# A change to a kernel

A Trainium2 kernel in raw Bass. Each change is traced through the code before it is run; then its result is given, and at the end why.

## The kernel

This version passes the check below. Parts that the changes do not touch are left out, as marked.

~~~python
import math
from contextlib import ExitStack
import concourse.bass as bass
from concourse import mybir
P = 128
ALU = mybir.AluOpType
ACT = mybir.ActivationFunctionType
F32 = mybir.dt.float32
F32R = mybir.dt.float32r
I32 = mybir.dt.int32
AX_X = mybir.AxisListType.X
HEAD_DIM = 32
HEADS_PER_GROUP = P // HEAD_DIM
TOK = 512
SUB = TOK // P
EPS = 1e-5
MASK_BIAS = -10000.0
class Memory:
    def __init__(self, nc, stack, phase):
        self.nc, self.stack, self.phase, self.sems = nc, stack, phase, []
# ... lines 21 to 24 left out
    def sbuf(self, name, shape, dtype=F32):
        return self.stack.enter_context(self.nc.sbuf_tensor(f"{self.phase}_{name}", shape, dtype))
    def psum(self, name, shape):
        return self.stack.enter_context(self.nc.psum_tensor(f"{self.phase}_{name}", shape, F32))
    def sem(self, name):
        self.sems.append(self.nc.alloc_semaphore(f"{self.phase}_{name}"))
        return self.sems[-1]
def wait_alone(eng, sem, value, passed):
    eng.wait_ge(sem, value)
    eng.sem_inc(passed, 1)
# ... lines 35 to 39 left out
def make_identity(nc, pool, identity, ident_done):
    nc.gpsimd.memset(identity[:], 0.0).then_inc(ident_done, 1)
    pool.wait_ge(ident_done, 1)
    nc.gpsimd.affine_select(out=identity[:], in_=identity[:], compare_op=ALU.not_equal, fill=1.0, base=0,
                            pattern=[[-1, P]], channel_multiplier=1).then_inc(ident_done, 1)
# ... lines 45 to 66 left out
        identity = m.sbuf("identity", [P, P])
# ... lines 68 to 90 left out
        turned = m.psum("turned", [P, n_turned, TOK])
# ... lines 92 to 96 left out
        ident_done = m.sem("ident_done")
        waits_passed = m.sem("waits_passed")
# ... lines 99 to 435 left out
    second = first = 0
# ... lines 437 to 440 left out
    sum_ready = {}
# ... lines 442 to 463 left out
        start, _, what = min(ready, key=lambda choice: choice[1]) if ready else min(choices)
# ... lines 465 to 489 left out
def attention_phase(nc, name, q_t, k_t, v, out, keys, tiles_per_stage, mask_rows=None):
    tokens = q_t.shape[2]
    batches = k_t.shape[2] // keys
    features = q_t.shape[1]
    groups_per_batch = features // P
    r_tiles = tiles_per_stage
    span = r_tiles * TOK
    stages_per_group = tokens // batches // span
    groups = batches * groups_per_batch
    stages = groups * stages_per_group
    heads = HEADS_PER_GROUP
    scale = 1.0 / math.sqrt(HEAD_DIM)
    masked = mask_rows is not None
    base = 3 * HEAD_DIM
    score_rows = base + (2 if masked else 0)
    exp_rows = score_rows + 2
    long = keys >= TOK
    n_k = -(-keys // P)
# ... lines 508 to 514 left out
        items = [(a, s, k0) for a in range(heads) for s in range(r_tiles * SUB) for k0 in range(0, keys, TOK)]
    else:
        items = [(a, s, 0) for a in range(heads) for s in range(0, r_tiles * SUB, 2)]
    parts = 1 if long else 2
    ring = 3 if long else 2
    n_items = len(items)
    per_head = n_items // heads
    n_reads = n_items + 1
    n_max = heads * r_tiles * SUB
    n_turned = n_max if n_max <= 32 else P
    p_slots = 8 if long else 4
# ... lines 526 to 530 left out
    n_sums = len(sum_ends)
    pool_ops = []
    for n, (a, b) in enumerate(sum_ends):
        pool_ops += [("pair", p) for p in range(a, b + 1)] + [("sum", n)] * (b > a)
    pair_slots = 4
# ... lines 536 to 546 left out
        at = 2 * sum_ends[p][1] + sum_lag
# ... lines 548 to 556 left out
    at = schedule.index(("first", n_parts - 1, 1))
    for _ in range(2):
# ... lines 559 to 564 left out
        at, (what, n, of) = schedule.index(after), job
# ... lines 566 to 573 left out
        last_sum = [job for job in schedule if job[0] == "add_up" and job[1] == (r + 1) * sums_per_tile - 1][0]
        of = last_sum[2]
# ... lines 576 to 583 left out
    tail += [(what, r, 0) for r in range(r_tiles) for what in ("take_weighted", "take_total", "divide")
             if (what, r, -1) in schedule]
# ... lines 586 to 589 left out
        what, number, of = job
# ... lines 591 to 600 left out
            if what == "second" and number == heads * (steps - n_k + tiles[-1]) + heads - 1:
                traffic.append((n, "k", j, of))
            if what == "weigh" and number == steps - n_k + tiles[-1]:
# ... lines 604 to 606 left out
    with ExitStack() as stack:
        m = Memory(nc, stack, name)
        k_move = m.sbuf("k_move", [P, heads, keys], F32R)
        k_hold = m.sbuf("k_hold", [P, heads, keys], F32R)
        q_hold = m.sbuf("q_hold", [P, heads, span], F32R)
        q_move = m.sbuf("q_move", [P, 2, heads, span], F32R)
        v_sb = m.sbuf("v_sb", [P, n_k, P])
        expo = m.sbuf("expo", [P, p_slots, heads, TOK])
        pair_sum = m.sbuf("pair_sum", [P, pair_slots, heads, TOK])
        ones = m.sbuf("ones", [P, HEAD_DIM])
        identity = m.sbuf("identity", [P, P])
        part_max = m.sbuf("part_max", [P, n_max, keys // TOK]) if long else None
        row_max = m.sbuf("row_max", [P, n_turned])
        max_high = m.sbuf("max_high", [n_max, P], F32R)
        max_low = m.sbuf("max_low", [n_max, P], F32R)
        sums = m.sbuf("sums", [P, TOK])
        inverse = m.sbuf("inverse", [P, TOK])
        unscaled = m.sbuf("unscaled", [P, TOK])
        mean = m.sbuf("mean", [P, 2, TOK])
        first = m.psum("first", [P, ring, TOK])
        second = m.psum("second", [P, ring, TOK])
        weighted = m.psum("weighted", [P, n_acc, TOK])
        total = m.psum("total", [P, n_acc, TOK])
        ident_done = m.sem("ident_done")
        first_constants = m.sem("first_constants")
        second_constants = m.sem("second_constants")
        k_move_loaded = [m.sem(f"k_move_loaded{h}") for h in range(len(head_sets))]
        k_hold_loaded = [m.sem(f"k_hold_loaded{j}") for j in range(len(sets))]
        v_loaded = [m.sem(f"v_loaded{j}") for j in range(len(sets))]
        q_hold_loaded = [m.sem(f"q_hold_loaded{h}") for h in range(len(head_sets))]
        q_move_loaded = m.sem("q_move_loaded")
        max_loaded = m.sem("max_loaded")
        first_done = m.sem("first_done")
        first_read = m.sem("first_read")
        row_max_done = m.sem("row_max_done")
        turned = m.sem("turned")
        max_high_done = m.sem("max_high_done")
        second_done = m.sem("second_done")
        exp_done = m.sem("exp_done")
        pool_done = m.sem("pool_done")
        weighted_done = m.sem("weighted_done")
        total_done = m.sem("total_done")
        sums_read = m.sem("sums_read")
        weighted_read = m.sem("weighted_read")
        inverse_done = m.sem("inverse_done")
        mean_done = m.sem("mean_done")
        out_stored = [m.sem(f"out_stored{u}") for u in range(2)]
        waits_passed = m.sem("waits_passed")
        def ge(eng, sem, value, alone=False):
            if isinstance(value, int) and value <= 0:
                return
            if alone and not isinstance(value, int):
                wait_alone(eng, sem, value, waits_passed)
            else:
                eng.wait_ge(sem, value)
        k_count = 16 * (3 + masked)
        n_constants = 2 + masked
        with nc.Block() as block:
            @block.sync
            def _(sp):
                def stacked(dst, src, parts, rows, cols, sem):
                    for j, part in enumerate(parts):
                        sp.dma_start(dst[j * HEAD_DIM:(j + 1) * HEAD_DIM].bitcast(F32),
                                     src[part, rows, cols].rearrange("(a d) t -> d a t", d=HEAD_DIM)).then_inc(sem, 16)
                def group_of(g):
                    return g // groups_per_batch, g % groups_per_batch
                def mask_of(b, n_heads, k0, n):
                    return mask_rows[b, :, k0:k0 + n].unsqueeze(1).to_broadcast([2, n_heads, n])
                def load_k_move(g, h):
                    b, group = group_of(g)
                    a, n = head_sets[h][0], len(head_sets[h])
                    stacked(k_move[:, a:a + n], k_t, (0, 0, 1), bass.ds(group * P + a * HEAD_DIM, n * HEAD_DIM),
                            bass.ds(b * keys, keys), k_move_loaded[h])
                    if masked:
                        sp.dma_start(k_move[base:base + 2, a:a + n].bitcast(F32), mask_of(b, n, 0, keys)).then_inc(
                            k_move_loaded[h], 16)
                def load_k_hold(g, j):
                    b, group = group_of(g)
                    k0, n = sets[j][0] * width, len(sets[j]) * width
                    stacked(k_hold[:, :, k0:k0 + n], k_t, (0, 0, 1), bass.ds(group * P, P),
                            bass.ds(b * keys + k0, n), k_hold_loaded[j])
                    if masked:
                        sp.dma_start(k_hold[base:base + 2, :, k0:k0 + n].bitcast(F32), mask_of(b, heads, k0, n)).then_inc(
                            k_hold_loaded[j], 16)
                def load_v(g, j):
                    b, group = group_of(g)
                    k0, n = sets[j][0], len(sets[j])
                    sp.dma_start(v_sb[0:width, k0:k0 + n],
                                 v[bass.ds(b * keys + k0 * width, n * width), bass.ds(group * P, P)]
                                 .rearrange("(k p) d -> p k d", p=width)).then_inc(v_loaded[j], 16)
                def query_slice(i, r=0, n=span):
                    b, group = group_of(i // stages_per_group)
                    return group, bass.ds(b * (tokens // batches) + (i % stages_per_group) * span + r * TOK, n)
                def load_q_hold(i, h):
                    group, cols = query_slice(i)
                    a, n = head_sets[h][0], len(head_sets[h])
                    stacked(q_hold[:, a:a + n], q_t, (0, 1, 0), bass.ds(group * P + a * HEAD_DIM, n * HEAD_DIM), cols,
                            q_hold_loaded[h])
                def load_q_move(i):
                    group, cols = query_slice(i)
                    stacked(q_move[:, i % 2], q_t, (0, 1, 0), bass.ds(group * P, P), cols, q_move_loaded)
                def load_max(i):
                    ge(sp, first_read, n_reads * (i + 1), alone=True)
                    for row, src in ((score_rows, max_high), (score_rows + 1, max_low)):
                        sp.dma_start(q_move[row:row + 1, i % 2].rearrange("o a (s t) -> o (a s) t", t=P).bitcast(F32),
                                     src[:].bitcast(F32)).then_inc(max_loaded, 16)
                def store_out(i, r):
                    n = i * r_tiles + r
                    ge(sp, mean_done, n + 1, alone=True)
                    group, cols = query_slice(i, r, TOK)
                    sp.dma_start(out[bass.ds(group * P, P), cols], mean[:, r % n_acc]).then_inc(out_stored[r % n_acc], 16)
                def stage(i, g, qt):
# ... lines 719 to 723 left out
                    after = (i + 2) // stages_per_group if isinstance(i, int) or stages_per_group == 1 else g + 1
# ... lines 725 to 778 left out
            def _(pool):
# ... lines 780 to 786 left out
                def add_pairs(i):
# ... lines 788 to 805 left out
            def _(pe):
                def first_pass(i, part):
                    n, half = part // parts, part % parts
                    a, s, k0 = items[n]
# ... lines 810 to 815 left out
                    if long:
                        mm = nc.tensor.matmul(first[:, n % ring],
# ... lines 818 to 820 left out
                    else:
                        mm = nc.tensor.matmul(first[:, n % ring, half * keys:(half + 1) * keys],
# ... lines 823 to 826 left out
                def turn_max(i):
                    ge(pe, row_max_done, i + 1)
                    nc.tensor.transpose(first[0:n_turned, 0, 0:P], row_max[:], identity[:]).then_inc(turned, 1)
                def second_pass(i, n):
# ... lines 831 to 839 left out
                    held = n - ring if n >= ring else (heads * steps - 1 - n) // ring * ring + n - heads * steps
# ... lines 841 to 844 left out
                def weigh(i, t):
# ... lines 846 to 853 left out
                    for a in range(heads):
                        cols = slice(a * HEAD_DIM, (a + 1) * HEAD_DIM)
                        mm = nc.tensor.matmul(weighted[cols, r % n_acc], v_sb[0:width, k, cols],
                                              expo[0:width, t % p_slots, a], start=k == 0, stop=k == n_k - 1)
                    mm.then_inc(weighted_done, 1)
                def add_up(i, p):
                    r, k = p // sums_per_tile, p % sums_per_tile
                    a, b = sum_ends[p]
                    op = pool_ops.index(("sum", p) if b > a else ("pair", a))
                    slot = a % pair_slots
                    if k == 0:
                        ge(pe, sums_read, i * r_tiles + r - n_acc + 1)
                    ge(pe, pool_done, len(pool_ops) * i + op + 1)
                    for a in range(heads):
                        cols = slice(a * HEAD_DIM, (a + 1) * HEAD_DIM)
                        mm = nc.tensor.matmul(total[cols, r % n_acc], ones[0:width], pair_sum[0:width, slot, a],
                                              start=k == 0, stop=k == sums_per_tile - 1)
                    mm.then_inc(total_done, 1)
# ... lines 872 to 901 left out
            def _(act):
                def exponential(i, n):
                    t, a = n // heads, n % heads
                    if a == 0:
                        ge(act, weighted_done, steps * i + t - p_slots + 1)
                        if t % 2 == 0:
                            last = (t - p_slots) // 2 % (r_tiles * pairs)
                            ge(act, pool_done,
                               len(pool_ops) * (i - (t < p_slots)) + pool_ops.index(("pair", last)) + 1)
                    ge(act, second_done, heads * steps * i + n + 1)
                    nc.scalar.activation(expo[0:width, t % p_slots, a], second[0:width, n % ring], ACT.Exp,
                                         scale=scale).then_inc(exp_done, 1)
                def take_weighted(i, r):
                    n = i * r_tiles + r
                    ge(act, weighted_done, steps * i + n_k * (r + 1))
                    ge(act, mean_done, n)
                    nc.scalar.activation(unscaled[:], weighted[:, r % n_acc], ACT.Copy).then_inc(weighted_read, 1)
# ... lines 919 to 938 left out
            def _(dve):
                if masked:
                    nc.vector.memset(q_hold[base:base + 2].bitcast(F32), 1.0).then_inc(first_constants, 1)
                nc.vector.memset(row_max[:], 0.0).then_inc(first_constants, 1)
                nc.vector.memset(ones[:], 1.0).then_inc(first_constants, 1)
                dve.wait_ge(first_constants, n_constants)
                def maxima(i, n):
                    a, s, k0 = items[n]
                    ge(dve, first_done, n_items * i + n + 1)
                    if long:
# ... lines 949 to 951 left out
                        nc.vector.tensor_reduce(part_max[:, a * r_tiles * SUB + s, k:k + 1], first[:, n % ring],
                                                AX_X, ALU.max).then_inc(first_read, 1)
                    else:
                        if n == 0:
                            ge(dve, turned, i)
                        at = a * r_tiles * SUB + s
                        nc.vector.tensor_reduce(
                            row_max[:, at:at + 2], first[:, n % ring, 0:2 * keys].rearrange("p (s k) -> p s k", k=keys),
                            AX_X, ALU.max).then_inc(first_read if n < n_items - 1 else row_max_done, 1)
                def split_max(i):
                    if long:
                        ge(dve, first_read, n_reads * i + n_items)
                        ge(dve, turned, i)
                        nc.vector.tensor_reduce(row_max[:, 0:n_max], part_max[:], AX_X, ALU.max).then_inc(row_max_done, 1)
                    ge(dve, max_loaded, 32 * i)
                    ge(dve, turned, i + 1)
                    nc.vector.tensor_copy(max_high[:], first[0:n_max, 0, 0:P]).then_inc(max_high_done, 1)
                    ge(dve, max_high_done, i + 1)
                    nc.vector.tensor_tensor(max_low[:], first[0:n_max, 0, 0:P], max_high[:].bitcast(F32),
                                            ALU.subtract).then_inc(first_read, 1 if long else 2)
                def divide(i, r, part):
                    n = i * r_tiles + r
                    if part < 2:
                        ge(dve, sums_read, n + 1)
                        ge(dve, mean_done, n)
                        cols = slice(part * (TOK // 2), (part + 1) * (TOK // 2))
                        nc.vector.reciprocal(inverse[:, cols], sums[:, cols]).then_inc(inverse_done, 1)
                    else:
                        u = r % n_acc
                        ge(dve, inverse_done, 2 * (n + 1))
                        ge(dve, weighted_read, n + 1)
                        ge(dve, out_stored[u], 16 * (i * (r_tiles // n_acc) + r // n_acc))
                        nc.vector.tensor_tensor(mean[:, u], unscaled[:], inverse[:], ALU.mult).then_inc(mean_done, 1)
                def stage(i, with_last, with_next):
                    pending = []
                    for what, n, of in schedule:
                        if of == -1 and not with_last or of == 1 and not with_next:
                            continue
                        if what == "first" and n % parts == parts - 1:
                            maxima(i + 1, n // parts)
                        elif what == "turn":
                            split_max(i + 1)
                        elif what == "divide":
                            pending += [(i + of, n, part) for part in range(3)]
                        if pending and (what == "second" and n % 2 == 1 or not with_next):
                            divide(*pending.pop(0))
                    for job in pending:
                        divide(*job)
                for n in range(n_items):
                    maxima(0, n)
                split_max(0)
                stage(0, False, True)
                with dve.Fori(1, stages - 1) as i:
                    stage(i, True, True)
                stage(stages - 1, True, False)
                for what, n, _ in tail:
# ... lines 1008 to 1013 stand in the diff
    chunks = dim // P
    pieces = next(n for n in range(-(-keys // P), keys) if keys % n == 0)
    piece = keys // pieces
    assert keys <= TOK
    with ExitStack() as stack:
        m = Memory(nc, stack, "context")
        raw = m.sbuf("raw", [P, 2, chunks, dim])
        w_high = m.sbuf("w_high", [P, 2, chunks, dim], F32R)
        w_low = m.sbuf("w_low", [P, 2, chunks, dim], F32R)
        c_raw = m.sbuf("c_raw", [P, chunks, keys])
        c_high = m.sbuf("c_high", [P, chunks, keys], F32R)
        c_low = m.sbuf("c_low", [P, chunks, keys], F32R)
        k_high = m.sbuf("k_high", [P, chunks, keys], F32R)
        k_low = m.sbuf("k_low", [P, chunks, keys], F32R)
        v_sb = m.sbuf("v_sb", [P, pieces, dim])
        mask_raw = m.sbuf("mask_raw", [batches, batch_keys], I32)
        bias = m.sbuf("bias", [batches, batch_keys])
        bias_high = m.sbuf("bias_high", [batches, batch_keys], F32R)
        bias_low = m.sbuf("bias_low", [batches, batch_keys], F32R)
        result = m.psum("result", [P, 4 + pieces, TOK])
# ... lines 1034 to 1043 left out
        with nc.Block() as block:
            @block.sync
            def _(sp):
# ... lines 1047 to 1051 left out
                for part, src in ((0, bias_high), (1, bias_low)):
                    sp.dma_start(mask_rows[:, part], src[:].bitcast(F32)).then_inc(stored, 16)
                for g in range(chunks):
                    sp.wait_ge(result_ready, g + 1)
                    for part, src in ((0, k_high), (1, k_low)):
                        sp.dma_start(k_t[part, g * P:(g + 1) * P, :], src[:, g].bitcast(F32)).then_inc(stored, 16)
                for n in range(pieces):
                    sp.wait_ge(result_ready, chunks + n + 1)
                    sp.dma_start(v[n * piece:(n + 1) * piece, :], v_sb[0:piece, n]).then_inc(stored, 16)
                sp.wait_ge(stored, 16 * (2 + 2 * chunks + pieces))
            @block.scalar
            def _(act):
                act.wait_ge(c_loaded, 16)
                nc.scalar.activation(c_high[:], c_raw[:], ACT.Copy).then_inc(high_done, 1)
                for k in range(2):
                    act.wait_ge(w_loaded[k], 16)
                    nc.scalar.activation(w_high[:, k], raw[:, k], ACT.Copy).then_inc(high_done, 1)
                for g in range(chunks):
                    act.wait_ge(product_done, g + 1)
                    nc.scalar.activation(k_high[:, g], result[:, g, 0:keys], ACT.Copy).then_inc(k_high_done, 1)
            @block.vector
            def _(dve):
                dve.wait_ge(high_done, 1)
                nc.vector.tensor_tensor(c_low[:], c_raw[:], c_high[:].bitcast(F32), ALU.subtract).then_inc(split_done, 1)
                for k in range(2):
                    dve.wait_ge(high_done, k + 2)
                    nc.vector.tensor_tensor(w_low[:, k], raw[:, k], w_high[:, k].bitcast(F32),
                                            ALU.subtract).then_inc(split_done, 1)
# ... lines 1080 to 1096 left out
            def _(pe):
                pe.wait_ge(split_done, 2)
                for g in range(chunks):
                    for c in range(chunks):
                        cols = slice(g * P, (g + 1) * P)
                        mm = product(nc, result[:, g, 0:keys], (w_high[:, 0, c, cols], w_low[:, 0, c, cols]),
# ... lines 1103 to 1105 left out
                for n in range(pieces):
                    for c in range(chunks):
                        cols = slice(n * piece, (n + 1) * piece)
                        mm = product(nc, result[0:piece, chunks + n], (c_high[:, c, cols], c_low[:, c, cols]),
                                     (w_high[:, 1, c], w_low[:, 1, c]), c == 0, c == chunks - 1)
                    mm.then_inc(product_done, 1)
def mlp_phase(nc, x_in, xn, w1, b1, w2, b2, out):
# ... lines 1113 to 1119 left out
    ring = 4
    slots = 2
    with ExitStack() as stack:
# ... lines 1123 to 1152 left out
        waits_passed = m.sem("waits_passed")
# ... lines 1154 to 1164 left out
        with nc.Block() as block:
            @block.sync
            def _(sp):
# ... lines 1168 to 1175 left out
                def load_set(k):
# ... lines 1177 to 1179 left out
                    if k % 2 == 0:
                        src = w1.rearrange("(c p) n -> p c n", p=P)[:, :, j * per_set * P:(j + 1) * per_set * P]
                    else:
                        src = w2.rearrange("(k p) n -> p k n", p=P)[:, j * per_set:(j + 1) * per_set]
# ... lines 1184 to 1206 left out
            def _(pe):
                def first_product(t, u, j):
# ... lines 1209 to 1214 left out
                    cols = slice(j % per_set * P, (j % per_set + 1) * P)
                    for c in range(chunks):
                        mm = product(nc, hidden_sum[:, j % ring],
# ... lines 1218 to 1220 left out
                def second_product(t, j):
# ... lines 1222 to 1224 left out
                    for s in range(SUB):
                        if j == 0 and not (isinstance(t, int) and t == 0):
                            pe.wait_ge(out_done, SUB * (t - 1) + s + 1)
                        cols = slice(s * P, (s + 1) * P)
                        mm = product(nc, out_sum[:, s], (h_high[:, j % slots, cols], h_low[:, j % slots, cols]),
# ... lines 1230 to 1243 left out
            def _(act):
# ... lines 1245 to 1250 left out
                def split_high(k):
                    act.wait_ge(w_loaded[k % 2], 16 * (k // 2 + 1))
                    to = w1_high if k % 2 == 0 else w2_high
                    nc.scalar.activation(to[:, k // 2], raw[:, k % 2], ACT.Copy).then_inc(w_high_done, 1)
# ... lines 1255 to 1264 left out
            def _(dve):
                def split_h(t, j):
# ... lines 1267 to 1271 left out
                    nc.vector.tensor_tensor(h_low[:, j % slots], h[:, j % 2], h_high[:, j % slots].bitcast(F32),
                                            ALU.subtract).then_inc(h_ready, 1)
                def add_bias(t, u):
                    dve.wait_ge(x_loaded[u], 16 * (t // 2 + 1))
                    for s in range(SUB):
                        nc.vector.tensor_tensor(x[:, u, s], x[:, u, s], b2_row[:], ALU.add).then_inc(bias_added, 1)
                def finish(t, u):
                    dve.wait_ge(h_used, steps * (t + 1))
                    dve.wait_ge(bias_added, SUB * (t + 1))
                    for s in range(SUB):
                        nc.vector.tensor_tensor(x[:, u, s], out_sum[:, s], x[:, u, s], ALU.add).then_inc(out_done, 1)
# ... lines 1283 to 1291 left out
                def split_low(k):
                    dve.wait_ge(w_high_done, k + 1)
                    high, low = (w1_high, w1_low) if k % 2 == 0 else (w2_high, w2_low)
                    nc.vector.tensor_tensor(low[:, k // 2], raw[:, k % 2], high[:, k // 2].bitcast(F32),
                                            ALU.subtract).then_inc(w_ready, 1)
                split_low(0)
                split_low(1)
                dve.wait_ge(bias_loaded, 32)
                in_pairs(dve, tile)
                finish(tiles - 1, 1)
def transformer_block(nc, x, ctx_t, mask, ln0_w, ln0_b, wq, wk, wv, sa_w, ln1_w, ln1_b, cq_w, ck_w, cv_w, ca_w,
                      ln2_w, ln2_b, fc1_w, fc1_b, fc2_w, fc2_b, out):
    tokens, dim = x.shape
    batches, batch_keys = mask.shape
    def scratch(name, shape):
        return nc.dram_tensor(name, shape, F32, kind="Internal").ap()
    q_t = scratch("q_t", [2, dim, tokens])
    k_t = scratch("k_t", [2, dim, tokens])
    v = scratch("v", [tokens, dim])
    self_t = scratch("self_t", [dim, tokens])
    x1 = scratch("x1", [tokens, dim])
    cq_t = scratch("cq_t", [2, dim, tokens])
    ck_t = scratch("ck_t", [2, dim, batches * batch_keys])
    cv = scratch("cv", [batches * batch_keys, dim])
    mask_rows = scratch("mask_rows", [batches, 2, batch_keys])
    cross_t = scratch("cross_t", [dim, tokens])
# ... lines 1318 to 1324 stand in the diff
    token_phase(nc, "late", x1, ln2_w, ln2_b, attn=cross_t, proj_w=ca_w, x_out=x2, xn_out=xn_t)
    mlp_phase(nc, x2, xn_t, fc1_w, fc1_b, fc2_w, fc2_b, out)
def kernel(**inputs):
    import numpy as np
    import concourse.bacc as bacc
    from concourse.bass_utils import run_bass_kernel_spmd
    def arr(name):
        return np.asarray(inputs[name])
    def turned(a):
        return np.ascontiguousarray(a.T)
    def columns(a):
        return np.ascontiguousarray(a.reshape(-1, P).T)
    x = arr("x")
    batches, length, dim = x.shape
    w = {k: arr(f"L0_xattn_{k}") for k in ("ln0_w", "ln0_b", "qkv_w", "sa_proj_w", "ln1_w", "ln1_b", "q_w", "k_w", "v_w",
                                           "ca_proj_w", "ln2_w", "ln2_b", "fc1_w", "fc1_b", "fc2_w", "fc2_b")}
    arrays = {
        "x": np.ascontiguousarray(x.reshape(batches * length, dim)),
        "ctx_t": turned(arr("ctx_1024").reshape(-1, dim)),
        "mask": np.ascontiguousarray(arr("mask_BxS2_ik0")),
# ... lines 1345 to 1360 left out
~~~

## The check

Each version is built for the chip and then run in the instruction-level simulator with its race detector on. The run must end, and the outputs must be finite and agree with the reference within bounds. A version can fail by a data race, a semaphore race, a deadlock, NaN or inf, wrong values, a read of memory that it has not written, or a refusal by the build. The simulator fills memory that was never written with NaN and refuses most reads of bytes that still belong to an earlier tile. The race detector takes semaphore waits and drains, with what follows from them, as order. Queue order serves between TensorE's matmuls and transposes, except in the row-tile case below; on another engine it does not order a compute instruction's write after an earlier compute instruction's read, whatever the distance. It also counts as data races, when nothing orders them, two engines on one PSUM bank and 32-partition quadrant, reads included; two matmuls from different row tiles of one tiling mode into one bank and quadrant; and two Pool instructions in which different Q7 cores both read or both write the same 16 partitions, the cores being counted from each operand's start partition. A wait on an engine's compute instruction covers its earlier compute instructions. Most reads of SBUF or PSUM bytes last written under another tensor's name are refused, padding included.

## Change 1, to the kernel above

~~~diff
--- before.py
+++ after.py
@@ -1008,6 +1008,418 @@
                     if what == "divide":
                         for part in range(3):
                             divide(stages - 1, n, part)
+def self_phase(nc, name, q_t, k_t, v, out, batches):
+    tokens, features = q_t.shape[2], q_t.shape[1]
+    keys = tokens // batches
+    heads = HEADS_PER_GROUP
+    groups_per_batch = features // P
+    stages_per_group = keys // TOK
+    groups = batches * groups_per_batch
+    stages = groups * stages_per_group
+    scale = 1.0 / math.sqrt(HEAD_DIM)
+    base = 3 * HEAD_DIM
+    exp_rows = base + 2
+    n_k = keys // P
+    n_items = heads * SUB * (keys // TOK)
+    per_head = n_items // heads
+    n_max = heads * SUB
+    n_reads = n_items + 1
+    n_seconds = heads * n_k
+    blocks = n_k // 2
+    per_block = 2 * heads
+    firsts_per_block = n_items // blocks
+    ahead = per_head
+    turn_after = 2
+    ring = 3
+    p_slots = 8
+    pair_slots = 4
+    pieces = 4
+    k_set = n_k // 4
+    pool_ops = [("pair", 0), ("pair", 1), ("pair", 2), ("merge", 1), ("pair", 3), ("pair", 4), ("pair", 5), ("merge", 4),
+                ("pair", 6), ("pair", 7)]
+    summed = [0, 1, 3, 4, 6, 7]
+    sum_ready = [pool_ops.index(("merge", p) if ("merge", p) in pool_ops else ("pair", p)) + 1 for p in summed]
+    n_sums = len(summed)
+    sums_after = {0: [(-1, 4)], 1: [(-1, 5)], 4: [(0, 0), (0, 1)], 5: [(0, 2)], 7: [(0, 3)]}
+    slot_sum = {0: [0, 3], 1: [1], 2: [4], 3: [2, 5]}
+    items = [(a, s, k0) for a in range(heads) for s in range(SUB) for k0 in range(0, keys, TOK)]
+    in_ring = [0, 1] + [(n + turn_after) % ring for n in range(turn_after, n_items)]
+    turn_slot = turn_after % ring
+    def reads_until(i, n):
+        if n < turn_after:
+            return n_reads * i + n + (1 if isinstance(i, int) and i == 0 else 0)
+        return n_reads * i + n + 1
+    def reads_until_turned(i):
+        if isinstance(i, int) and i == stages - 1:
+            return n_reads * (i + 1)
+        return n_reads * (i + 1) + turn_after
+    def slot_free(i, slot, before):
+        earlier = [n for n in range(before) if in_ring[n] == slot]
+        turn = slot == turn_slot and before > turn_after
+        if not earlier or (turn and earlier[-1] < turn_after):
+            if turn:
+                return reads_until_turned(i - 1) if not (isinstance(i, int) and i == 0) else 0
+            if isinstance(i, int) and i == 0:
+                return 0
+            return reads_until(i - 1, [n for n in range(n_items) if in_ring[n] == slot][-1])
+        return reads_until(i, earlier[-1])
+    first_of = [[] for _ in range(blocks)]
+    for n in range(n_items):
+        at = n + ahead
+        first_of[n // firsts_per_block].append((1, at) if at < n_items else (2, at - n_items))
+    with ExitStack() as stack:
+        m = Memory(nc, stack, name)
+        k_move = m.sbuf("k_move", [P, heads, keys], F32R)
+        k_hold = m.sbuf("k_hold", [P, heads, keys], F32R)
+        q_hold = m.sbuf("q_hold", [P, heads, TOK], F32R)
+        q_move = m.sbuf("q_move", [P, 2, heads, TOK], F32R)
+        v_sb = m.sbuf("v_sb", [P, n_k, P])
+        expo = m.sbuf("expo", [P, p_slots, heads, TOK])
+        pair_sum = m.sbuf("pair_sum", [P, pair_slots, heads, TOK])
+        ones = m.sbuf("ones", [P, HEAD_DIM])
+        identity = m.sbuf("identity", [P, P])
+        part_max = m.sbuf("part_max", [P, n_max, keys // TOK])
+        row_max = m.sbuf("row_max", [P, n_max])
+        max_high = m.sbuf("max_high", [n_max, P], F32R)
+        max_low = m.sbuf("max_low", [n_max, P], F32R)
+        unscaled = m.sbuf("unscaled", [P, TOK])
+        mean = m.sbuf("mean", [P, TOK])
+        first = m.psum("first", [P, ring, TOK])
+        second = m.psum("second", [P, ring, TOK])
+        weighted = m.psum("weighted", [P, TOK])
+        total = m.psum("total", [P, TOK])
+        ident_done = m.sem("ident_done")
+        ones_done = m.sem("ones_done")
+        rows_set = m.sem("rows_set")
+        k_move_loaded = [m.sem(f"k_move_loaded{a}") for a in range(heads)]
+        k_hold_loaded = [m.sem(f"k_hold_loaded{j}") for j in range(4)]
+        v_loaded = [m.sem(f"v_loaded{j}") for j in range(4)]
+        q_hold_loaded = [m.sem(f"q_hold_loaded{a}") for a in range(heads)]
+        q_move_loaded = m.sem("q_move_loaded")
+        max_loaded = m.sem("max_loaded")
+        first_done = m.sem("first_done")
+        first_read = m.sem("first_read")
+        row_max_done = m.sem("row_max_done")
+        turned = m.sem("turned")
+        max_high_done = m.sem("max_high_done")
+        second_done = m.sem("second_done")
+        exp_done = m.sem("exp_done")
+        pool_done = m.sem("pool_done")
+        weighted_done = m.sem("weighted_done")
+        total_done = m.sem("total_done")
+        weighted_read = m.sem("weighted_read")
+        inverse_done = m.sem("inverse_done")
+        mean_done = m.sem("mean_done")
+        out_stored = m.sem("out_stored")
+        waits_passed = m.sem("waits_passed")
+        def ge(eng, sem, value, alone=False):
+            if isinstance(value, int) and value <= 0:
+                return
+            if alone and not isinstance(value, int):
+                wait_alone(eng, sem, value, waits_passed)
+            else:
+                eng.wait_ge(sem, value)
+        with nc.Block() as block:
+            @block.sync
+            def _(sp):
+                def stacked(dst, src, parts, rows, cols, sem):
+                    for j, part in enumerate(parts):
+                        sp.dma_start(dst[j * HEAD_DIM:(j + 1) * HEAD_DIM].bitcast(F32),
+                                     src[part, rows, cols].rearrange("(a d) t -> d a t", d=HEAD_DIM)).then_inc(sem, 16)
+                def group_of(g):
+                    return g // groups_per_batch, g % groups_per_batch
+                def load_k_move(g, a):
+                    b, group = group_of(g)
+                    stacked(k_move[:, a:a + 1], k_t, (0, 0, 1), bass.ds(group * P + a * HEAD_DIM, HEAD_DIM),
+                            bass.ds(b * keys, keys), k_move_loaded[a])
+                def load_k_hold(g, j):
+                    b, group = group_of(g)
+                    k0, n = j * k_set * P, k_set * P
+                    stacked(k_hold[:, :, k0:k0 + n], k_t, (0, 0, 1), bass.ds(group * P, P), bass.ds(b * keys + k0, n),
+                            k_hold_loaded[j])
+                def load_v(g, j):
+                    b, group = group_of(g)
+                    k0 = j * k_set
+                    sp.dma_start(v_sb[:, k0:k0 + k_set],
+                                 v[bass.ds(b * keys + k0 * P, k_set * P), bass.ds(group * P, P)]
+                                 .rearrange("(k p) d -> p k d", p=P)).then_inc(v_loaded[j], 16)
+                def query_slice(i):
+                    b, group = group_of(i // stages_per_group)
+                    return group, bass.ds(b * keys + (i % stages_per_group) * TOK, TOK)
+                def load_q_hold(i, a):
+                    group, cols = query_slice(i)
+                    stacked(q_hold[:, a:a + 1], q_t, (0, 1, 0), bass.ds(group * P + a * HEAD_DIM, HEAD_DIM), cols,
+                            q_hold_loaded[a])
+                def load_q_move(i):
+                    group, cols = query_slice(i)
+                    stacked(q_move[:, i % 2], q_t, (0, 1, 0), bass.ds(group * P, P), cols, q_move_loaded)
+                def load_max(i):
+                    ge(sp, first_read, reads_until_turned(i), alone=True)
+                    for row, src in ((base, max_high), (base + 1, max_low)):
+                        sp.dma_start(q_move[row:row + 1, i % 2].rearrange("o a (s t) -> o (a s) t", t=P).bitcast(F32),
+                                     src[:].bitcast(F32)).then_inc(max_loaded, 16)
+                def store_out(i):
+                    ge(sp, mean_done, i + 1, alone=True)
+                    group, cols = query_slice(i)
+                    sp.dma_start(out[bass.ds(group * P, P), cols], mean[:]).then_inc(out_stored, 16)
+                def period(i, g, qt):
+                    number = i if isinstance(i, int) else None
+                    has_next = number is None or number < stages - 1
+                    has_after = number is None or number < stages - 2
+                    new_next = (qt + 1) % stages_per_group == 0 and has_next
+                    new_after = (qt + 2) % stages_per_group == 0 and has_after
+                    after = (i + 2) // stages_per_group if number is not None else g + 1
+                    def heads_free(a):
+                        if has_after:
+                            ge(sp, first_done, n_items * (i + 1) + per_head * (a + 1), alone=True)
+                            load_q_hold(i + 2, a)
+                            if new_after:
+                                load_k_move(after, a)
+                    def k_free(j):
+                        if new_next:
+                            ge(sp, second_done, n_seconds * i + heads * k_set * (j + 1), alone=True)
+                            load_k_hold(g + 1, j)
+                    def v_free(j):
+                        if new_next:
+                            ge(sp, weighted_done, n_k * i + k_set * (j + 1), alone=True)
+                            load_v(g + 1, j)
+                    if has_next:
+                        ge(sp, second_done, n_seconds * i, alone=True)
+                        ge(sp, q_move_loaded, 48 * (i + 1), alone=True)
+                        load_q_move(i + 1)
+                    heads_free(0)
+                    if qt == 0 and number != 0:
+                        ge(sp, weighted_done, n_k * i, alone=True)
+                        load_v(g, 3)
+                    k_free(0)
+                    heads_free(1)
+                    v_free(0)
+                    if number != 0:
+                        store_out(i - 1)
+                    k_free(1)
+                    heads_free(2)
+                    v_free(1)
+                    k_free(2)
+                    heads_free(3)
+                    if has_next:
+                        load_max(i + 1)
+                    v_free(2)
+                    k_free(3)
+                for a in range(heads):
+                    load_q_hold(0, a)
+                    load_k_move(0, a)
+                load_q_move(0)
+                sp.wait_ge(rows_set, 1)
+                for j in range(4):
+                    load_k_hold(0, j)
+                    load_v(0, j)
+                for a in range(heads):
+                    sp.wait_ge(first_done, per_head * (a + 1))
+                    load_q_hold(1, a)
+                sp.wait_ge(rows_set, 3)
+                load_max(0)
+                for qt in range(stages_per_group):
+                    period(qt, 0, qt)
+                with sp.Fori(1, groups - 1) as g:
+                    for qt in range(stages_per_group):
+                        period(g * stages_per_group + qt, g, qt)
+                for qt in range(stages_per_group):
+                    period((groups - 1) * stages_per_group + qt, groups - 1, qt)
+                store_out(stages - 1)
+                sp.wait_ge(out_stored, 16 * stages)
+            @block.gpsimd
+            def _(pool):
+                make_identity(nc, pool, identity, ident_done)
+                pool.wait_ge(ident_done, 2)
+                nc.gpsimd.memset(k_hold[base:base + 2].bitcast(F32), -1.0).then_inc(rows_set, 1)
+                for u in range(2):
+                    pool.wait_ge(rows_set, u + 1)
+                    nc.gpsimd.memset(q_move[base:base + 2, u].bitcast(F32), 0.0).then_inc(rows_set, 1)
+                pool.wait_ge(rows_set, 3)
+                def add_pairs(i):
+                    for at, (what, p) in enumerate(pool_ops):
+                        if what == "pair":
+                            t = 2 * p
+                            ge(pool, exp_done, n_seconds * i + heads * (t + 2))
+                            before = [n for n in slot_sum[p % pair_slots] if summed[n] < p]
+                            if before:
+                                ge(pool, total_done, n_sums * i + before[-1] + 1)
+                            else:
+                                ge(pool, total_done, n_sums * (i - 1) + slot_sum[p % pair_slots][-1] + 1)
+                            nc.gpsimd.tensor_tensor(pair_sum[:, p % pair_slots], expo[:, t % p_slots],
+                                                    expo[:, (t + 1) % p_slots], ALU.add).then_inc(pool_done, 1)
+                        else:
+                            ge(pool, pool_done, len(pool_ops) * i + at)
+                            nc.gpsimd.tensor_tensor(pair_sum[:, p % pair_slots], pair_sum[:, p % pair_slots],
+                                                    pair_sum[:, (p + 1) % pair_slots], ALU.add).then_inc(pool_done, 1)
+                add_pairs(0)
+                with pool.Fori(1, stages) as i:
+                    add_pairs(i)
+            @block.tensor
+            def _(pe):
+                def first_pass(i, n):
+                    a, s, k0 = items[n]
+                    if n % per_head == 0:
+                        ge(pe, q_hold_loaded[a], 48 * (i + 1))
+                        ge(pe, k_move_loaded[a], 48 * (i // stages_per_group + 1))
+                    ge(pe, first_read, slot_free(i, in_ring[n], n))
+                    nc.tensor.matmul(first[:, in_ring[n]], q_hold[0:base, a, s * P:(s + 1) * P],
+                                     k_move[0:base, a, k0:k0 + TOK], start=True, stop=True).then_inc(first_done, 1)
+                def turn_max(i):
+                    ge(pe, first_read, slot_free(i + 1, turn_slot, turn_after))
+                    ge(pe, row_max_done, i + 1)
+                    nc.tensor.transpose(first[0:n_max, turn_slot, 0:P], row_max[:], identity[:]).then_inc(turned, 1)
+                def second_pass(i, n):
+                    t, a = n // heads, n % heads
+                    if a == 0 and t % k_set == 0:
+                        ge(pe, k_hold_loaded[t // k_set], 48 * (i // stages_per_group + 1))
+                    if n == 0:
+                        ge(pe, q_move_loaded, 48 * (i + 1))
+                        ge(pe, max_loaded, 32 * (i + 1))
+                    held = n - ring if n >= ring else (n_seconds - 1 - n) // ring * ring + n - n_seconds
+                    ge(pe, exp_done, n_seconds * i + held + 1)
+                    nc.tensor.matmul(second[:, n % ring], k_hold[0:exp_rows, a, t * P:(t + 1) * P],
+                                     q_move[0:exp_rows, i % 2, a], start=True, stop=True).then_inc(second_done, 1)
+                def weigh(i, t):
+                    if t % k_set == 0:
+                        ge(pe, v_loaded[t // k_set], 16 * (i // stages_per_group + 1))
+                    if t == 0:
+                        ge(pe, weighted_read, i)
+                    ge(pe, exp_done, n_seconds * i + heads * (t + 1))
+                    for a in range(heads):
+                        cols = slice(a * HEAD_DIM, (a + 1) * HEAD_DIM)
+                        mm = nc.tensor.matmul(weighted[cols], v_sb[:, t, cols], expo[:, t % p_slots, a],
+                                              start=t == 0, stop=t == n_k - 1)
+                    mm.then_inc(weighted_done, 1)
+                def add_up(i, n):
+                    if n == 0:
+                        ge(pe, mean_done, i)
+                    ge(pe, pool_done, len(pool_ops) * i + sum_ready[n])
+                    for a in range(heads):
+                        cols = slice(a * HEAD_DIM, (a + 1) * HEAD_DIM)
+                        mm = nc.tensor.matmul(total[cols], ones[:], pair_sum[:, summed[n] % pair_slots, a],
+                                              start=n == 0, stop=n == n_sums - 1)
+                    mm.then_inc(total_done, 1)
+                def batch(i, j, with_last, with_this):
+                    for t in (2 * j - 2, 2 * j - 1):
+                        if t >= 0 and with_this:
+                            weigh(i, t)
+                        if t < 0 and with_last:
+                            weigh(i - 1, t + n_k)
+                    for of, n in sums_after.get(j, ()):
+                        if with_this if of == 0 else with_last:
+                            add_up(i + of, n)
+                def period(i, with_last, with_next, with_after):
+                    for j in range(blocks):
+                        for at in range(per_block):
+                            of, n = first_of[j][at]
+                            if with_next if of == 1 else with_after:
+                                first_pass(i + of, n)
+                            if of == 2 and n == turn_after - 1 and with_next:
+                                turn_max(i + 1)
+                            second_pass(i, j * per_block + at)
+                        batch(i, j, with_last, True)
+                pe.wait_ge(ident_done, 2)
+                pe.wait_ge(ones_done, 1)
+                for n in range(n_items):
+                    first_pass(0, n)
+                for n in range(turn_after):
+                    first_pass(1, n)
+                turn_max(0)
+                for n in range(turn_after, ahead):
+                    first_pass(1, n)
+                pe.wait_ge(rows_set, 3)
+                period(0, False, True, True)
+                with pe.Fori(1, stages - 2) as i:
+                    period(i, True, True, True)
+                period(stages - 2, True, True, False)
+                period(stages - 1, True, False, False)
+                batch(stages, 0, True, False)
+                batch(stages, 1, True, False)
+            @block.scalar
+            def _(act):
+                def exponential(i, n):
+                    t, a = n // heads, n % heads
+                    if a == 0:
+                        ge(act, weighted_done, n_k * i + t - p_slots + 1)
+                        if t % 2 == 0:
+                            p = (t - p_slots) // 2 % blocks
+                            ge(act, pool_done, len(pool_ops) * (i - (t < p_slots)) + pool_ops.index(("pair", p)) + 1)
+                    ge(act, second_done, n_seconds * i + n + 1)
+                    nc.scalar.activation(expo[:, t % p_slots, a], second[:, n % ring], ACT.Exp, scale=scale).then_inc(
+                        exp_done, 1)
+                def take_weighted(i):
+                    ge(act, weighted_done, n_k * (i + 1))
+                    ge(act, mean_done, i)
+                    nc.scalar.activation(unscaled[:], weighted[:], ACT.Copy).then_inc(weighted_read, 1)
+                def period(i, with_last):
+                    for n in range(n_seconds):
+                        exponential(i, n)
+                        if n == per_block + 1 and with_last:
+                            take_weighted(i - 1)
+                period(0, False)
+                with act.Fori(1, stages) as i:
+                    period(i, True)
+                take_weighted(stages - 1)
+            @block.vector
+            def _(dve):
+                nc.vector.memset(ones[:], 1.0).then_inc(ones_done, 1)
+                def maxima(i, n):
+                    a, s, k0 = items[n]
+                    ge(dve, first_done, n_items * i + n + 1)
+                    if n == 0:
+                        ge(dve, row_max_done, i)
+                    k = k0 // TOK
+                    nc.vector.tensor_reduce(part_max[:, a * SUB + s, k:k + 1], first[:, in_ring[n]], AX_X,
+                                            ALU.max).then_inc(first_read, 1)
+                    if n == n_items - 1:
+                        ge(dve, first_read, reads_until(i, n))
+                        ge(dve, turned, i)
+                        nc.vector.tensor_reduce(row_max[:], part_max[:], AX_X, ALU.max).then_inc(row_max_done, 1)
+                def split_max(i):
+                    ge(dve, max_loaded, 32 * i)
+                    ge(dve, turned, i + 1)
+                    nc.vector.tensor_copy(max_high[:], first[0:n_max, turn_slot, 0:P]).then_inc(max_high_done, 1)
+                    ge(dve, max_high_done, i + 1)
+                    nc.vector.tensor_tensor(max_low[:], first[0:n_max, turn_slot, 0:P], max_high[:].bitcast(F32),
+                                            ALU.subtract).then_inc(first_read, 1)
+                def invert(i, part):
+                    if part == 0:
+                        ge(dve, total_done, n_sums * (i + 1))
+                    cols = slice(part * (TOK // pieces), (part + 1) * (TOK // pieces))
+                    nc.vector.reciprocal(total[:, cols], total[:, cols]).then_inc(inverse_done, 1)
+                def divide(i):
+                    ge(dve, inverse_done, pieces * (i + 1))
+                    ge(dve, weighted_read, i + 1)
+                    ge(dve, out_stored, 16 * i)
+                    nc.vector.tensor_tensor(mean[:], total[:], unscaled[:], ALU.mult).then_inc(mean_done, 1)
+                def period(i, with_last, with_next, with_after):
+                    for j in range(blocks):
+                        for at in range(per_block):
+                            of, n = first_of[j][at]
+                            if with_next if of == 1 else with_after:
+                                maxima(i + of, n)
+                            if of == 2 and n == turn_after - 1 and with_next:
+                                split_max(i + 1)
+                            if with_last and j == 2 and at % 2 == 1:
+                                invert(i - 1, at // 2)
+                            if with_last and j == 3 and at == 1:
+                                divide(i - 1)
+                for n in range(n_items):
+                    maxima(0, n)
+                for n in range(turn_after):
+                    maxima(1, n)
+                split_max(0)
+                for n in range(turn_after, ahead):
+                    maxima(1, n)
+                period(0, False, True, True)
+                with dve.Fori(1, stages - 2) as i:
+                    period(i, True, True, True)
+                period(stages - 2, True, True, False)
+                period(stages - 1, True, False, False)
+                for part in range(pieces):
+                    invert(stages - 1, part)
+                divide(stages - 1)
 def context_phase(nc, ctx_t, mask, k_w, v_w, k_t, v, mask_rows):
     dim, keys = ctx_t.shape
     batches, batch_keys = mask.shape
@@ -1318,7 +1730,7 @@
     x2 = scratch("x2", [tokens, dim])
     xn_t = scratch("xn_t", [2, dim, tokens])
     token_phase(nc, "qkv", x, ln0_w, ln0_b, v_w=wv, v_out=v, qk=[(wq, q_t), (wk, k_t)])
-    attention_phase(nc, "self", q_t, k_t, v, self_t, tokens // batches, 1)
+    self_phase(nc, "self", q_t, k_t, v, self_t, batches)
     context_phase(nc, ctx_t, mask, ck_w, cv_w, ck_t, cv, mask_rows)
     token_phase(nc, "mid", x, ln1_w, ln1_b, attn=self_t, proj_w=sa_w, x_out=x1, qk=[(cq_w, cq_t)])
     attention_phase(nc, "cross", cq_t, ck_t, cv, cross_t, batch_keys, 4, mask_rows)
~~~

### Trace

1. Hunks in order.
- Hunk 1 adds `self_phase`: SBUF tensors `k_move` to `mean`; PSUM `first` (3 slots), `second` (3), `weighted`, `total`; its own semaphores; five engine programs. The maxima ring is interleaved with the transpose, the pair sums are partly merged on Pool, and the reciprocal is taken in place in `total`.
- Hunk 2 replaces the "self" `attention_phase` call with `self_phase`.

2. Sizes. `sums_after` reaches block 7 and `pool_ops` reaches pair 7, so the code presumes `n_k` = 16, i.e. 2048 keys. The shape itself is not printed. Then `n_items` = 64, `per_head` = 16, `n_reads` = 65, `n_seconds` = 64, `blocks` = 8, `ahead` = 16.
SBUF per partition: 32+32+8+16+8+64+32 = 192 KiB for the seven large tensors, plus about 6 KiB of small ones. That is 198 KiB against about 208 usable.
PSUM: 3+3+1+1 = 8 banks of 2 KiB, exactly full, and no tensor shares a bank.

3. Maxima ring. Is a slot overwritten before it is read? Items 0, 1, 2, 3, 4 take slots 0, 1, 1, 2, 0, and the transpose takes slot 2. DVE's `first_read` is 64 after stage 0, 66 after items 0 and 1 of stage 1, 67 after `split_max(0)`, and 68 after item 2.
`reads_until(1, 0)` = 65, `reads_until(1, 2)` = 68 and `reads_until_turned(0)` = 67 all agree. Item 2 waits for item 1 of its stage. Item 3 finds no earlier item, so it takes `reads_until_turned(i - 1)`. Item 0 waits for item 61 of the stage before, and item 1 for item 62.
`turn_max(i)` calls `slot_free(i+1, 2, 2)`, where `before > turn_after` is false, so it waits for item 63: 65i+64. In the last stage no later items exist; the count before the split is 65(stages-1)+64, then 65*stages, as the special case says. Each slot is guarded.

4. Row maxima. `maxima(i, 0)` waits `row_max_done` ≥ i before `part_max` is reused. Item 63 waits for its own read count and for `turned` ≥ i, so the previous transpose has read `row_max`. All 16x4 entries of `part_max` are written. `split_max` waits `max_loaded` 32*i before rewriting `max_high`, and `max_high_done` before the subtraction. A question is whether PE and DVE meet at the turn in the same order: both handle items 0 and 1 of stage i+2, then the turn of i+1, then item 2. They do.

5. Second pass. For n = 0, 1, 2 `held` gives -1, -3, -2: items 63, 61, 62 of the previous stage, which used slots 0, 1, 2. Rows 96 and 97 of `k_hold` are -1 from Pool and those of `q_move` hold the maxima. PE waits `k_hold_loaded`, `q_move_loaded`, `rows_set` 3 and `max_loaded` 32*(i+1), so the 98 rows are all written. The product is therefore score minus maximum, scaled in the Exp.

6. Pool start. A memset at partition 96 uses other cores, by the check's counting, than a 128-partition instruction. `pool.wait_ge(ident_done, 2)`, `pool.wait_ge(rows_set, u + 1)` and `pool.wait_ge(rows_set, 3)` separate them. The Trainium skill's GPSIMD page says that consecutive Pool instructions are no barrier between cores; these waits supply one.

7. Pair slots, where reuse is least obvious. Summed pairs 0, 1, 3, 4, 6, 7 lie in slots 0, 1, 3, 0, 2, 3, agreeing with `slot_sum`. Does pair 6 overwrite slot 2 while merge 1 (op 3) may still read it? Its `total_done` wait names only the earlier stage's sum. However, merge 4 (op 7) has waited `pool_done` 10i+7, which covers op 3, before pair 6 (op 8).
Does pair 1 of stage i overwrite slot 1 under merge 4 of stage i-1? Its own wait, 6(i-1)+2, is too early for that. Pair 0 just before it waits 6(i-1)+4, reached by `add_up(i-1, 3)`, which waited `sum_ready[3]` = 8, the end of merge 4. Ordered. Pairs 4, 5 and 7 wait for sums 0, 1 and 2 of the same stage. Each merge waits for its two inputs.

8. `expo`. Each t waits `weighted_done` 16i+t-7, and each even t waits for the pair that read that slot: t = 0 maps to pair 4 of the stage before, which read t = 8 and 9. For t ≥ 8 the same stage is used. At i = 0 the nonpositive values are skipped.

9. `total`. `invert` waits `total_done` 6(i+1) and writes the reciprocal into PSUM as fp32, which VectorE may do; four pieces give `inverse_done` 4(i+1). `divide` waits for it and takes one PSUM and one SBUF input, legal by the Trainium skill's PSUM page. The next `add_up(i, 0)` waits `mean_done` i, so PE does not enter the bank with DVE there, and start=True overwrites the reciprocal. `weighted` is read by ACT, and `weigh(i, 0)` waits `weighted_read` i. `unscaled` is guarded by `mean_done`, `mean` by `out_stored`.

10. Cycles among engines. In period i, PE reaches batch(i, 0) and finishes weights 14 and 15 of i-1; ACT takes them after exponential 9, whose second pass comes in block 1. Batch 1 then issues `weigh(i, 0)` and the last sum of i-1. DVE inverts in block 2 and divides at block 3, before PE needs `mean_done` i in batch 4. Exps of blocks 4 to 7 need pairs 0 to 3, whose sums come in batch(i-1, 7), (i, 0) and (i, 1). Pair 7 needs sum 2 from batch 5. Every source is issued before its waiter blocks it.

11. Loads. SP's `heads_free(0)` needs item 15 of i+1, issued a period earlier; its load serves item 0 of i+2 in block 6, ahead of `load_max(i+1)`, which needs the turn in block 6. `heads_free(3)` needs item 63, in block 5. Store i-1 waits a division in block 3, and the later SP waits follow PE order.
K sets are reloaded after 16(j+1) second passes; V set 3 at the next group's start after `weighted_done` 16i, and before batch 7 uses it. `k_move` is reloaded at qt = 2 for group g+1. `load_q_move(i+1)` waits `second_done` 64i, so its two-slot reuse is safe.

12. Semaphore races. Could two loads in flight share a count? `load_q_hold(i+2, a)` follows `first_done` of stage i+1's head a, whose matmul waited the earlier 48. `q_move_loaded` is waited explicitly. `load_max(i+1)` follows a split that waited 32(i+1). `out_stored` is waited by the division before the next store. Each count is full before the next load adds to it.

13. Ends. PE's last period omits next items; batch(stages, 0) and (stages, 1) finish the weights and sums 4 and 5. DVE inverts four pieces and divides. SP stores and waits 16*stages. Totals agree.

14. Weighing. No fault was found. The riskiest access is pair 1's rewrite of slot 1 after merge 4's read, closed by pair 0's wait on `slot_sum[p % pair_slots][-1] + 1` together with `sum_ready`. What is left is the unprinted sequence length and the `Memory` lines. The forecast is a pass.

Verdict before the run: it passes the check (chance of passing: 85 in 100).

### Result

The version passed the check. It also gave the right result on a Trainium2 chip.

## Why change 1 passed

A near version deadlocked:

~~~text
DeadlockException: Deadlock detected!
simulate(): machine quiescent with 55 timeline(s) still parked — deadlock:
  core 0 I-2601: parked on SemWait { wait: SyncWait { sync_type: semaphore, id: 121, ant_name: Some("self_first_done"), wait_mode: sem_ge_imm, wait_value: Some(128), wait_reg: None }, receive_overhead_ns: 0 }
  core 0 I-3491: parked on SemWait { wait: SyncWait { sync_type: semaphore, id: 130, ant_name: Some("self_total_done"), wait_mode: sem_ge_imm, wait_value: Some(2), wait_reg: None }, receive_overhead_ns: 35 }
[cut]
~~~

From that version to this one:

~~~diff
--- before.py
+++ after.py
@@ -1042,5 +1042,5 @@
     n_sums = len(summed)
     sums_after = {0: [(-1, 4)], 1: [(-1, 5)], 4: [(0, 0), (0, 1)], 5: [(0, 2)], 7: [(0, 3)]}
-    slot_sum = {0: [0, 3], 1: [1], 2: [1, 4], 3: [2, 5]}
+    slot_sum = {0: [0, 3], 1: [1], 2: [4], 3: [2, 5]}
     items = [(a, s, k0) for a in range(heads) for s in range(SUB) for k0 in range(0, keys, TOK)]
     in_ring = [0, 1] + [(n + turn_after) % ring for n in range(turn_after, n_items)]
~~~

The easiest place to break is the Pool wait before slot 2 of `pair_sum` is rewritten, taken from `slot_sum`. Pair 2 is never summed alone: `("merge", 1)` adds it into pair 1, and that result is sum 1. Of the summed pairs, only pair 6 (sum 4) lies in slot 2.

With `2: [4]`, pair 2 finds no earlier sum in its stage, since `summed[4]` = 6, and waits for `total_done` 6(i-1)+5, the previous stage's read of the slot. In stage 0 that is no wait. Pair 6 also waits only for the previous stage's sum. This stage's read of pair 2 by merge 1 (op 3) is covered by merge 4, which waits for `pool_done` 10i+7 before pair 6 is issued.

The near version's `2: [1, 4]` makes `before` = [1] for pair 2, so in stage 0 Pool waits for `total_done` 2. Sum 1 on PE waits for `pool_done` 4, the end of merge 1, which stands behind pair 2. The message's `self_total_done` wait of 2 is likely pair 2's. PE then stops in block 4 with 64+56 = 120 first passes, so the `self_first_done` wait of 128 stays parked too. The rule comes from the code: a producer must not wait for a sum that its own output feeds.

The trace in hindsight. The forecast was right. Step 7 decided it: it checked the summed slots against `slot_sum` and found merge 4's wait guarding pair 6. It did not walk pair 2's own wait, the line on which the near version hung; pair 1's slot was named riskiest instead. Step 10 is false in "pairs 0 to 3, whose sums come in batch(i-1, 7), (i, 0) and (i, 1)": those batches issue sums 3, 4 and 5 of stage i-1, which pairs 0, 2 and 3 wait on; pair 1 waits for sum 1 of that stage. The sums of pairs 0 to 3 come in blocks 4 and 5. Step 2's guess of 2048 keys fits the near run, where a wait of 128 is two stages of 64 items. The pass leaves no failure from the left-out `Memory` lines in this run.

To carry over. When buffer slots are freed by counts of sums and some outputs are merged before being summed, check for each producer that the sum it waits for does not itself need that producer's output, and that each merge's read of a slot is ordered before the slot is rewritten.
